# A change to a kernel

A Trainium2 kernel in raw Bass. Each change is traced through the code before it is run; then its result is given, and at the end why.

## The inputs

From the reference program:

~~~python
kernel_name = 'mk_conv_attn_hybrid_d2_conv_nchw384_r4_2e5aeb'
~~~

The reference program's inputs, by name, type and shape:

~~~text
x: float32 [32, 96, 32, 32]
L0_conv_qkv_w: float32 [96, 288]
L0_conv_proj_w: float32 [96, 96]
L0_conv_proj_b: float32 [96]
L0_conv_ln_g: float32 [96]
L0_conv_ln_b: float32 [96]
L0_conv_fc1_w: float32 [96, 384]
L0_conv_fc1_b: float32 [384]
L0_conv_fc2_w: float32 [384, 96]
L0_conv_fc2_b: float32 [96]
L1_attn_Wk: float32 [96, 96]
L1_attn_Wq: float32 [96, 96]
L1_attn_Wv: float32 [96, 96]
L1_attn_Wp: float32 [96, 96]
L1_attn_bp: float32 [96]
L1_ffn_W1: float32 [384, 96]
L1_ffn_b1: float32 [384]
L1_ffn_W2: float32 [96, 384]
L1_ffn_b2: float32 [96]
~~~

## The kernel

This version passes the check below. Parts that the changes do not touch are left out, as marked.

~~~python
import concourse.bass as bass
from concourse import mybir
from contextlib import ExitStack
import math
FP32 = mybir.dt.float32
BF16 = mybir.dt.bfloat16
U32 = mybir.dt.uint32
ALU = mybir.AluOpType
ACT = mybir.ActivationFunctionType
AX = mybir.AxisListType
BATCH, C, SIDE = 32, 96, 32
L = SIDE * SIDE
P = 128
TILES = L // P
BANK = 512
HIDDEN = 4 * C
CHUNKS = HIDDEN // P
GN_CH = C // 32
LIN_HEADS, LIN_DIM = 8, C // 8
HEADS, HD = 6, C // 6
# ... lines 21 to 24 left out
STACK = 6 * HD
GROUPS = 5
GB = BATCH // GROUPS
QB, QEPS = 128.0, 1e-5
NEG = -1.0e30
def _bcast(ap, axis, n):
    ap = ap.unsqueeze(axis)
    shape = list(ap.shape)
    shape[axis] = n
    return ap.broadcast_to(shape)
def _above(sem_wait, sem, value):
    if not isinstance(value, int) or value > 0:
        sem_wait(sem, value)
def _constants(nc, ctx):
    def sb(name, shape, dt=FP32):
        return ctx.enter_context(nc.sbuf_tensor(name, shape, dt))
    w = {}
    w["ident"] = sb("ident", [P, P])
    w["ident_bf"] = sb("ident_bf", [P, P], BF16)
    w["mask_queries"] = sb("mask_queries", [P, P], BF16)
    w["centre"] = sb("centre", [C, C])
# ... lines 46 to 48 left out
    w["wq_t"] = sb("wq_t", [C, C])
    w["fc1"] = sb("fc1", [C, HIDDEN])
    w["fc1_bias"] = sb("fc1_bias", [P, CHUNKS])
    w["fc2"] = sb("fc2", [P, CHUNKS, C])
    w["proj"] = sb("proj", [C, C])
    w["out_bias"] = sb("out_bias", [C, 1])
    w["w_attn"] = sb("w_attn", [C, 4 * C])
    w["wp"] = sb("wp", [C, C])
# ... lines 57 to 63 stand in the diff
    ctx = ExitStack()
    with ctx:
        def sb(name, shape, dt=FP32):
            return ctx.enter_context(nc.sbuf_tensor(name, shape, dt))
        def sem(name):
            return ctx.enter_context(nc.semaphore(name))
        g_fc1 = sb("g_fc1", [C, HIDDEN])
        fc1_raw = sb("fc1_raw", [C, HIDDEN])
        fc2_raw = sb("fc2_raw", [P, CHUNKS, C])
# ... lines 73 to 95 left out
        bank = [ctx.enter_context(nc.psum_tensor(f"prep{i}", [P, BANK], FP32)) for i in range(8)]
        loaded, made = sem("prep_loaded"), sem("prep_made")
        products, step = sem("prep_products"), sem("prep_step")
        gs1, gs2 = HIDDEN // GROUPS, C // GROUPS
        loads = [
# ... lines 101 to 103 left out
            (fc2_raw[:, :, :], A["L0_conv_fc2_w"].rearrange("(k p) c -> p k c", p=P)),
            (qkv3[:, 0, :], A["L1_attn_Wq"]),
            (qkv3[:, 1, :], A["L1_attn_Wk"]),
            (qkv3[:, 2, :], A["L1_attn_Wv"]),
            (w["wp"][:, :], A["L1_attn_Wp"]),
            (w1_raw[:, :, :], A["L1_ffn_W1"].rearrange("(k p) c -> p k c", p=P)),
            (w2_raw[:, :], A["L1_ffn_W2"]),
            (w["w1"][C:C + 1, :], A["L1_ffn_b1"].rearrange("(a n) -> a n", a=1)),
            (lng[:, :], A["L0_conv_ln_g"].rearrange("(n a) -> n a", a=1)),
            (lnb[:, :], A["L0_conv_ln_b"].rearrange("(n a) -> n a", a=1)),
            (fc1b[:, :], A["L0_conv_fc1_b"].rearrange("(k p) -> p k", p=P)),
# ... lines 115 to 121 stand in the diff
        with nc.Block() as block:
            @block.sync
            def _(sp):
                with nc.allow_non_contiguous_dma(reason="bias columns, once"):
                    for dst, src in loads:
                        sp.dma_start(dst, src).then_inc(loaded, 16)
                sp.wait_ge(loaded, 16 * NLOADS)
            @block.gpsimd
            def _(pool):
                def link(ins, n):
                    ins.then_inc(made, 1)
# ... lines 133 to 158 left out
            def _(dve):
                cnt = [0]
                def link(ins):
                    cnt[0] += 1
                    ins.then_inc(step, 1)
# ... lines 164 to 175 left out
                link(dve.tensor_copy(attn_raw[:, 3 * C:4 * C], w["ident"][0:C, 0:C]))
# ... lines 177 to 200 left out
                    link(dve.tensor_tensor(w["w1"][0:C, c1], z1[:, c1], n1[:, c1], ALU.subtract))
                    link(dve.tensor_scalar(z2[:, :, c2], w2_t[:, :, c2], m2[:, g:g + 1], None, ALU.is_gt))
                    link(dve.tensor_scalar(n2[:, :, c2], w2_t[:, :, c2], m2[:, g:g + 1], None, ALU.is_lt))
                    link(dve.tensor_tensor(w["w2"][:, :, c2], z2[:, :, c2], n2[:, :, c2], ALU.subtract))
            @block.tensor
            def _(pe):
# ... lines 207 to 218 left out
                for k in range(CHUNKS):
                    mm = pe.transpose(bank[7][:, k * C:(k + 1) * C], w2_raw[:, k * P:(k + 1) * P], idn[0:C, 0:C])
# ... lines 221 to 227 left out
def _pipeline(eng, body, items, stages, unroll, ahead=0):
    first = -(-(stages + 2) // unroll) * unroll
    count = (items - ahead - first) // unroll
# ... lines 231 to 242 left out
def conv_block(nc, w, x_in, x1, rows):
    with ExitStack() as ctx:
        def sb(name, shape, dt=FP32):
            return ctx.enter_context(nc.sbuf_tensor("cb_" + name, shape, dt))
        def sem(name):
            return ctx.enter_context(nc.semaphore("cb_" + name))
        X = sb("x", [C, 2, L])
        XR = sb("x_again", [C, 2, L])
        X1 = sb("x1", [C, 2, L])
# ... lines 252 to 257 left out
        SQ = sb("squares", [P, TILES, 3 * C])
        NS = sb("norm_sums", [P, TILES, 16])
        NR = sb("norm_roots", [P, 2, TILES, 16])
        VS = sb("var_sums", [P, TILES])
        VR = sb("var_roots", [P, TILES])
# ... lines 263 to 265 left out
        XN = sb("xn", [P, 2, TILES, C])
# ... lines 267 to 275 left out
        XNT = sb("xn_t", [C, L])
# ... lines 277 to 288 left out
        pq, pt, pf, po = (ctx.enter_context(nc.psum_tensor("cb_ps_" + n, [P, 2 * BANK], FP32))
                          for n in ("qkv", "turn", "hidden", "out"))
        KV, M_, G_ = po[0:C, 0:C], po[0:C, C:2 * C], po[0:C, 2 * C:2 * C + 3]
        x_loaded = [sem(f"x_loaded{i}") for i in range(2)]
        xr_loaded = [sem(f"xr_loaded{i}") for i in range(2)]
# ... lines 294 to 300 left out
        S = {n: sem(n) for n in names}
# ... lines 302 to 305 left out
            def _(sp):
                def body(i, r, lap, on):
                    if on(-1):
                        _above(sp.wait_ge, S["xs_ready"], i)
                        sp.dma_start(X[:, (r + 1) % 2, :], x_in[i + 1]).then_inc(x_loaded[(r + 1) % 2], 16)
                    if on(3):
                        _above(sp.wait_ge, S["x1_ready"], i - 4)
                        sp.dma_start(XR[:, (r + 1) % 2, :], x_in[i - 3]).then_inc(xr_loaded[(r + 1) % 2], 16)
                    if on(4):
                        sp.wait_ge(S["x1_ready"], i - 3)
                        sp.dma_start(x1[i - 4], X1[:, r, :]).then_inc(x1_stored[r], 16)
                    if on(7):
                        sp.wait_ge(S["low_ready"], i - 6)
                        sp.dma_start(rows[i - 7].rearrange("(t p) n -> p t n", p=P),
                                     PK[:, (r + 1) % 2, :, :].rearrange("p (t j) n -> p t (j n)", j=HEADS)
                                     ).then_inc(rows_stored[(r + 1) % 2], 16)
                _pipeline(sp, body, BATCH, 8, 2, ahead=1)
                for r in range(2):
                    sp.wait_ge(x1_stored[r], 16 * (BATCH // 2))
                    sp.wait_ge(rows_stored[r], 16 * (BATCH // 2))
# ... lines 326 to 504 left out
                def hidden(i, k):
                    for a in range(2):
                        if k:
                            pe.wait_ge(S["hid_ready"], 6 * (i - 2) + 2 * k + a - 1)
                        pe.matmul(pf[:, a * BANK:(a + 1) * BANK], w["fc1"][:, k * P:(k + 1) * P],
                                  XNT[:, a * BANK:(a + 1) * BANK], start=True, stop=True).then_inc(S["fc1_psum"], 1)
# ... lines 511 to 591 left out
    half = TILES // 2
# ... lines 593 to 597 left out
    half = TILES // 2
    return qb if qb < half else TILES - 1 - qb
def causal_attention(nc, w, rows, att):
    scale = C ** -0.5
# ... lines 602 to 606 left out
    SLOTS = 6
# ... lines 608 to 613 left out
    LAG = 11
# ... lines 615 to 618 left out
    with ExitStack() as ctx:
        def sb(name, shape, dt=FP32):
            return ctx.enter_context(nc.sbuf_tensor("at_" + name, shape, dt))
        def pb(name, shape, dt=FP32):
            return ctx.enter_context(nc.psum_tensor("at_ps_" + name, shape, dt))
        def sem(name):
            return ctx.enter_context(nc.semaphore("at_" + name))
# ... lines 626 to 630 left out
        QT = TURNED[:, :, 1, :, :].rearrange("p s t n -> p s (t n)")
# ... lines 632 to 641 left out
        AT = sb("att", [P, SLOTS, TILES, HD])
# ... lines 643 to 649 left out
        stored = [sem(f"stored{i}") for i in range(SLOTS)]
# ... lines 651 to 654 left out
        S = {n: sem(n) for n in names}
        src = rows.rearrange("b l (j n) -> (b l j) n", n=PACK).rearrange("(h t p) n -> h p t n", t=TILES, p=P)
        dst = att.rearrange("b l (j d) -> (b l j) d", d=HD).rearrange("(h t p) d -> h p t d", t=TILES, p=P)
        with nc.Block() as block:
            @block.sync
            def _(sp):
                def body(i, r, lap, on):
                    if on(0):
                        _above(sp.wait_ge, S["spread"], i)
                        sp.dma_start(ST[:, r, :, :], src[i]).then_inc(loaded[r], 16)
                    if on(1):
                        q = (r - 1) % SLOTS
                        if not on(0):
                            sp.wait_ge(S["spread"], i)
                        sp.dma_start_transpose(TURNED[:, q, :, :, :].rearrange("p m t n -> p (m t) n"),
                                               SPREAD[:, q, :, :, :].rearrange("p m t n -> p (m t n)")
                                               ).then_inc(turned_in[q], 16)
                    if on(6):
                        q = (r - 6) % SLOTS
                        sp.wait_ge(S["out_ready"], i - 5)
                        sp.dma_start(dst[i - 6][:, 0:HALF, :], AT[:, q, 0:HALF, :]).then_inc(stored[q], 16)
                        sp.dma_start(dst[i - 6][:, HALF:TILES, :], AT[:, q, TILES - 1:HALF - 1:-1, :]
                                     ).then_inc(stored[q], 16)
                _pipeline(sp, body, NHEADS, 7, SLOTS)
                for r in range(SLOTS):
                    sp.wait_ge(stored[r], 2 * 16 * (NHEADS // SLOTS))
# ... lines 681 to 720 left out
            def _(pe):
# ... lines 722 to 728 left out
                def turn_out(h, turned):
# ... lines 730 to 733 left out
                    for a in range(2):
                        mm = pe.transpose(bank[:, a * P:(a + 1) * P], OT[:, a * P:(a + 1) * P], w["ident"][:, :])
                    mm.then_inc(S["out_turned"], 1)
                def query_scores(h, r, lap, u):
# ... lines 738 to 742 left out
                    mm = pe.matmul(pq[:, u % QBANKS, 0:n], QT[0:STACK, slot, qb * P:(qb + 1) * P],
                                   KT[0:STACK, slot, k0:k0 + n], start=True, stop=True)
                    if k0 + n == (qb + 1) * P:
                        mm = pe.matmul(pq[:, u % QBANKS, n - P:n], w["ident_bf"][:, :], w["mask_queries"][:, :],
                                       start=False, stop=True, skip_group_check=True)
                    mm.then_inc(S["q_scores"], 1)
                def key_scores(h, slot, lands, u):
# ... lines 750 to 752 left out
                    bank_k, c0 = (slot * NU + u) % KBANKS, 0
                    for kb, q0, n in UNITS[u]:
                        mm = pe.matmul(pk[:, bank_k, c0:c0 + n * P], KT[:, slot, kb * P:(kb + 1) * P],
                                       QT[:, slot, q0 * P:(q0 + n) * P], start=(c0 == 0), stop=True,
                                       skip_group_check=True)
                        c0 += n * P
                    mm.then_inc(S["k_scores"], 1)
                def values(h, slot, v):
# ... lines 761 to 768 left out
                    c0 = 0
                    for kb, q0, n in UNITS[u]:
                        for qb in range(q0, q0 + n):
                            row, col = VW * _quarter(qb), P * (qb // HALF)
                            mm = pe.matmul(pv[row:row + VW, col:col + P], V[:, slot, kb, :],
# ... lines 774 to 777 left out
                def body(i, r, lap, on):
                    for u in range(NU):
                        if on(2):
                            for nq in range(NQ):
                                if QSTEP[nq] == u:
                                    query_scores(i - 2, r, lap, nq)
                        if u == MAX_TURN and on(3):
                            turn_max(i - 3, (r - 3) % SLOTS, not on(6))
                        back, v = 3 - (u - VALUES_LAG) // NU, (u - VALUES_LAG) % NU
                        if on(back) and v in BATCHES:
                            for x in BATCHES[v]:
                                values(i - back, (r - back) % SLOTS, x)
                        if u == OUT_TURN and on(5):
                            turn_out(i - 5, on(3))
                        back, k = 3 - (u - LAG) // NU, (u - LAG) % NU
                        if on(back):
                            key_scores(i - back, (r - back) % SLOTS, _dmas(lap, r, back, SLOTS), k)
                _pipeline(pe, body, NHEADS, 7, SLOTS)
            @block.scalar
            def _(act):
                def body(i, r, lap, on):
                    for u in range(NU):
                        back, k = 3 - (u - LAG) // NU, (u - LAG) % NU
                        if on(back):
# ... lines 802 to 807 left out
                            else:
                                _above(act.wait_ge, S["values"], NU * (h - 2) + k - DIAG + 1)
                                probs = PR[:, slot % 2, k - DIAG, :]
                            act.activation(probs, pk[:, (slot * NU + k) % KBANKS, :], ACT.Exp,
                                           scale=scale).then_inc(S["probs"], 1)
                        if u == MAX_COPY and on(3):
                            act.wait_ge(S["max_turned"], i - 2)
                            _above(act.wait_ge, max_in[(r - 5) % SLOTS], _dmas(lap, r, 5, SLOTS))
# ... lines 816 to 819 left out
                            act.dma_start(QT[STACK:STACK + 2, q, :], MT[:, q % 2, :]).then_inc(max_in[q], 16)
                        if u == OUT_COPY and on(5):
                            act.wait_ge(S["values"], NU * (i - 4))
                            act.activation(OT[:, :], pv[:, :], ACT.Copy).then_inc(S["out_copied"], 1)
                _pipeline(act, body, NHEADS, 7, SLOTS)
            @block.vector
            def _(dve):
# ... lines 827 to 830 left out
                def body(i, r, lap, on):
                    for u, (qb, k0, n) in enumerate(QUNITS):
                        if u == OUT_QUNIT and on(5):
                            q = (r - 5) % SLOTS
                            dve.wait_ge(S["out_turned"], i - 4)
                            dve.reciprocal(RC[:, :], out_ps[:, :, HD]).then_inc(S["recip"], 1)
                            dve.wait_ge(S["recip"], i - 4)
                            _above(dve.wait_ge, stored[q], 2 * _dmas(lap, r, 5 + SLOTS, SLOTS))
                            dve.tensor_tensor(AT[:, q, :, :], out_ps[:, :, 0:HD], _bcast(RC[:, :], 2, HD),
                                              ALU.mult).then_inc(S["out_ready"], 1)
                        if on(2):
                            dve.wait_ge(S["q_scores"], NQ * (i - 2) + u + 1)
                            dve.tensor_reduce(MX[:, r % 2, qb, k0 // BANK:k0 // BANK + 1], pq[:, u % QBANKS, 0:n], AX.X,
                                              ALU.max).then_inc(S["unit_max"], 1)
                    if on(2):
                        dve.wait_ge(S["unit_max"], NQ * (i - 1))
                        _above(dve.wait_ge, S["max_parts"], i - 2)
                        dve.tensor_reduce(NM[:, :], MX[:, r % 2, :, :], AX.X, ALU.max,
                                          negate=True).then_inc(S["head_max"], 1)
                        dve.wait_ge(S["head_max"], i - 1)
                        _above(dve.wait_ge, S["max_turned"], i - 3)
                        dve.tensor_copy(MP[:, r % 2, 0:TILES], NM[:, :]).then_inc(S["max_high"], 1)
                        dve.wait_ge(S["max_high"], i - 1)
# ... lines 854 to 862 stand in the diff
        def sem(name):
            return ctx.enter_context(nc.semaphore("ff_" + name))
# ... lines 865 to 1118 stand in the diff
    with ExitStack() as ctx:
        w = _constants(nc, ctx)
# ... lines 1121 to 1127 stand in the diff
def kernel(**inputs):
    import numpy as _np
    import concourse.bacc as _bacc
    from concourse import mybir as _mybir
    from concourse.bass_utils import run_bass_kernel_spmd as _run
    nc = _bacc.Bacc("TRN2", target_bir_lowering=False, num_devices=1)
    arrays, args = {}, {}
    for name in _INS:
        a = _np.ascontiguousarray(inputs[name])
        arrays[f"in_{name}_dram"] = a
        args[name] = nc.dram_tensor(f"in_{name}_dram", a.shape, _mybir.dt.from_np(a.dtype), kind="ExternalInput").ap()
    out = nc.dram_tensor("out_0_dram", (BATCH, C, SIDE, SIDE), _mybir.dt.from_np(_np.dtype("float32")),
                         kind="ExternalOutput").ap()
# ... lines 1141 to 1143 left out
~~~

## The check

Each version is built for the chip and then run in the instruction-level simulator with its race detector on. The run must end, and the outputs must be finite and agree with the reference within bounds. A version can fail by a data race, a semaphore race, a deadlock, NaN or inf, wrong values, a read of memory that it has not written, or a refusal by the build. The simulator fills memory that was never written with NaN and refuses most reads of bytes that still belong to an earlier tile.

## Change 1, to the kernel above

~~~diff
--- before.py
+++ after.py
@@ -57,7 +57,6 @@
     w["bp"] = sb("bp", [C, 1])
     w["w1"] = sb("w1", [C + 1, HIDDEN])
     w["w2"] = sb("w2", [P, CHUNKS, C])
-    w["b2"] = sb("b2", [C, 1])
     w["eps"] = sb("eps", [P, 1])
     return w
 def prepare(nc, w, A):
@@ -115,7 +114,6 @@
             (fc2b[:, :], A["L0_conv_fc2_b"].rearrange("(n a) -> n a", a=1)),
             (projb[:, :], A["L0_conv_proj_b"].rearrange("(n a) -> n a", a=1)),
             (w["bp"][:, :], A["L1_attn_bp"].rearrange("(n a) -> n a", a=1)),
-            (w["b2"][:, :], A["L1_ffn_b2"].rearrange("(n a) -> n a", a=1)),
         ]
         NLOADS = len(loads)
         MADE = 14
@@ -854,9 +852,13 @@
                         dve.tensor_tensor(MP[:, r % 2, TILES:2 * TILES], NM[:, :], MP[:, r % 2, 0:TILES],
                                           ALU.subtract).then_inc(S["max_parts"], 1)
                 _pipeline(dve, body, NHEADS, 7, SLOTS)
-def project_and_ffn(nc, w, att, x1, y_out):
+def project_and_ffn(nc, w, att, x1, x2, y_out, b2):
     LIMIT = QB - QEPS
-    REST = BATCH - GROUPS * GB
+    FULL = GROUPS * GB
+    LAG = GB
+    OUT_LAG = 2 * GB + 1
+    QP, QT = C // 3, L // 4
+    SLOTS = GB + 1
     with ExitStack() as ctx:
         def sb(name, shape, dt=FP32):
             return ctx.enter_context(nc.sbuf_tensor("ff_" + name, shape, dt))
@@ -865,254 +867,299 @@
         AR = sb("att_rows", [P, 2, TILES, C])
         X1 = sb("x1", [C, 2, L])
         AT = sb("att_t", [C, L])
-        X2 = sb("x2", [C, GB, L])
-        SQ = sb("squares", [P, TILES, C])
+        X2 = sb("x2", [C, 3, L])
+        SQ = sb("squares", [P, TILES, C + 1])
+        MINUS_HALF = sb("minus_half", [P, TILES])
         VS = sb("var_sums", [P, TILES])
-        VR = sb("var_roots", [P, TILES])
         SCALE = sb("scale", [P, TILES])
-        XN = sb("xn", [P, 2, TILES, C])
+        XN = sb("xn", [P, TILES, C])
         XNT = sb("xn_t", [C + 1, L])
-        Y1 = sb("hidden", [P, GB, CHUNKS, L])
-        Y2 = sb("ffn", [C, GB, L])
-        OUT = sb("out", [C, 2, L])
-        G1, G2 = sb("max1", [P, GB * CHUNKS]), sb("max2", [C, GB])
+        Y1 = sb("hidden", [P, SLOTS, CHUNKS, L])
+        Y2 = sb("ffn", [P, SLOTS, 3, QT])
+        XR = sb("x2_again", [P, 4, 3, QT])
+        OUT = sb("out", [P, 4, 3, QT])
+        G1, G2 = sb("max1", [P, 2, GB * CHUNKS]), sb("max2", [P, 2, GB])
         ROW = sb("row_of_ones", [1, P])
-        M1, M2 = sb("group_max1", [P, 4]), sb("group_max2", [C, 4])
+        M1, M2 = sb("group_max1", [P, GROUPS, 4]), sb("group_max2", [P, GROUPS, 4])
+        B2 = sb("b2", [P, 3])
         pt, py, pc, pf = (ctx.enter_context(nc.psum_tensor("ff_ps_" + n, [P, 2 * BANK], FP32))
                           for n in ("turn", "out", "centred", "hidden"))
         xc = pc[:, :].rearrange("p (a n) -> p a n", a=2)[:, :, 0:4 * C]
+        row_ps, spread_ps = pc[0:1, BANK - P:BANK], pc[:, 2 * BANK - 1:2 * BANK]
         a_loaded = [sem(f"att_loaded{i}") for i in range(2)]
         x_loaded = [sem(f"x1_loaded{i}") for i in range(2)]
-        stored = [sem(f"stored{i}") for i in range(2)]
-        names = ("ones_set att_turned att_copied y_done x2_ready xc_done squares var_sums var_roots scale xn_ready "
+        x2_stored = [sem(f"x2_stored{i}") for i in range(3)]
+        xr_loaded = [sem(f"x2_again_loaded{i}") for i in range(4)]
+        stored = [sem(f"stored{i}") for i in range(4)]
+        b2_loaded = sem("b2_loaded")
+        names = ("ones_set half_set att_turned att_copied y_done x2_ready xc_done squares var_sums scale xn_ready "
                  "xn_turned xnt_ready y1_psum y1_copied y1_max max1 all_max1 scale1 gelu h_ready y2_psum y2_ready "
                  "y2_max max2 all_max2 scale2 limited out_ready").split()
         S = {n: sem(n) for n in names}
-        def groups(eng, body):
-            body(0, lambda j: j, GB)
-            with eng.Fori(1, GROUPS) as g:
-                body(g, lambda j: g * GB + j, GB)
-            body(GROUPS, lambda j: GROUPS * GB + j, REST)
-        def first(g):
-            return isinstance(g, int) and g == 0
+        def quarters(dram):
+            return dram.rearrange("(b c) (q t) -> q c b t", c=QP, t=QT)
         with nc.Block() as block:
             @block.sync
             def _(sp):
-                def load(j, entry):
-                    sp.dma_start(AR[:, j % 2, :, :], att[entry].rearrange("(t p) c -> p t c", p=P)
-                                 ).then_inc(a_loaded[j % 2], 16)
-                    sp.dma_start(X1[:, j % 2, :], x1[entry]).then_inc(x_loaded[j % 2], 16)
-                def body(g, n, size):
-                    for j in range(GB):
-                        if not first(g):
-                            sp.wait_ge(S["out_ready"], n(j + 1) - GB)
-                            sp.dma_start(y_out[n(j) - GB], OUT[:, j % 2, :]).then_inc(stored[j % 2], 16)
-                        if size == GB:
-                            sp.wait_ge(S["att_turned"], n(j + 1))
-                            sp.wait_ge(S["x2_ready"], n(j + 1))
-                            load(j, n(j + 2))
-                    if size == REST:
-                        for j in range(REST):
-                            sp.wait_ge(S["x2_ready"], n(j + 1))
-                            sp.dma_start(y_out[n(j)], X2[:, j, :]).then_inc(stored[j % 2], 16)
-                load(0, 0)
-                load(1, 1)
-                groups(sp, body)
-                for r in range(2):
-                    sp.wait_ge(stored[r], 16 * (BATCH // 2))
+                def load(n):
+                    sp.dma_start(AR[:, n % 2, :, :], att[n].rearrange("(t p) c -> p t c", p=P)
+                                 ).then_inc(a_loaded[n % 2], 16)
+                    sp.dma_start(X1[:, n % 2, :], x1[n]).then_inc(x_loaded[n % 2], 16)
+                load(0)
+                load(1)
+                with nc.allow_non_contiguous_dma(reason="bias columns, once"):
+                    for q in range(4):
+                        sp.dma_start(B2[q * QP:(q + 1) * QP, :], b2.rearrange("(b c) -> c b", c=QP)
+                                     ).then_inc(b2_loaded, 16)
+                for r in range(-2, FULL + OUT_LAG):
+                    n, s = r + 2, r - OUT_LAG
+                    if n < BATCH:
+                        sp.wait_ge(S["att_turned"], n + 1)
+                        sp.wait_ge(S["x2_ready"], n + 1)
+                        if n + 2 < BATCH:
+                            load(n + 2)
+                        sp.dma_start(x2[n] if n < FULL else y_out[n], X2[:, n % 3, :]).then_inc(x2_stored[n % 3], 16)
+                    m = s + 2
+                    if 0 <= m < FULL:
+                        _above(sp.wait_ge, S["out_ready"], m - 3)
+                        sp.wait_ge(x2_stored[m % 3], 16 * (m // 3 + 1))
+                        for q in range(4):
+                            sp.dma_start(XR[q * QP:(q + 1) * QP, m % 4, :, :], quarters(x2[m])[q]
+                                         ).then_inc(xr_loaded[m % 4], 16)
+                    if s >= 0:
+                        sp.wait_ge(S["out_ready"], s + 1)
+                        for q in range(4):
+                            sp.dma_start(quarters(y_out[s])[q], OUT[q * QP:(q + 1) * QP, s % 4, :, :]
+                                         ).then_inc(stored[s % 4], 16)
+                for i in range(3):
+                    sp.wait_ge(x2_stored[i], 16 * len(range(i, BATCH, 3)))
+                for i in range(4):
+                    sp.wait_ge(stored[i], 64 * len(range(i, FULL, 4)))
             @block.tensor
             def _(pe):
                 pe.wait_ge(S["ones_set"], 2)
-                def body(g, n, size):
-                    full = size == GB
-                    def hidden(j, k):
+                def hidden(n, k):
+                    for a in range(2):
+                        _above(pe.wait_ge, S["y1_copied"], 6 * n + 2 * k + a - 1)
+                        pe.matmul(pf[:, a * BANK:(a + 1) * BANK], w["w1"][:, k * P:(k + 1) * P],
+                                  XNT[:, a * BANK:(a + 1) * BANK], start=True, stop=True).then_inc(S["y1_psum"], 1)
+                def row_of_maxima(M, g, name, all_name):
+                    pe.wait_ge(S[name], 2 * g + 1)
+                    pe.transpose(row_ps, M[:, g, 0:1], w["ident"][:, :]).then_inc(S[all_name], 1)
+                def spread_max(M, g, name, all_name):
+                    pe.wait_ge(S[name], 2 * g + 2)
+                    pe.matmul(spread_ps, ROW[:, :], M[0:1, g, 1:2], start=True, stop=True).then_inc(S[all_name], 1)
+                for r in range(-2, FULL + LAG + 1):
+                    n, m, s = r + 2, r + 1, r - LAG
+                    if 0 <= r < FULL:
+                        pe.wait_ge(S["xn_ready"], r + 1)
+                        pe.wait_ge(S["att_copied"], r + 2)
+                        for t in range(TILES):
+                            mm = pe.transpose(pt[0:C, t * P:(t + 1) * P], XN[:, t, :], w["ident"][:, :])
+                        mm.then_inc(S["xn_turned"], 1)
+                    if r >= GB and r % GB == 0 and r <= FULL:
+                        spread_max(M1, r // GB - 1, "max1", "all_max1")
+                    if 0 <= m < FULL:
+                        pe.wait_ge(S["x2_ready"], m + 1)
+                        for t in range(TILES):
+                            if t == 4 and r >= GB and r % GB == 0:
+                                pe.wait_ge(S["scale1"], 2 * (r // GB) - 1)
+                            if t == 4 and r >= OUT_LAG and r % GB == 1:
+                                pe.wait_ge(S["scale2"], 2 * (r // GB) - 3)
+                            c0 = (t // 4) * BANK + (t % 4) * C
+                            mm = pe.matmul(pc[:, c0:c0 + C], X2[:, m % 3, t * P:(t + 1) * P], w["centre"][:, :],
+                                           start=True, stop=True)
+                        mm.then_inc(S["xc_done"], 1)
+                    if 0 <= r < FULL:
+                        pe.wait_ge(S["xnt_ready"], r + 1)
+                        hidden(r, 0)
+                    if n < BATCH:
+                        pe.wait_ge(a_loaded[n % 2], 16 * (n // 2 + 1))
+                        _above(pe.wait_ge, S["att_copied"], n)
+                        for t in range(TILES):
+                            mm = pe.transpose(pt[0:C, t * P:(t + 1) * P], AR[:, n % 2, t, :], w["ident"][:, :])
+                        mm.then_inc(S["att_turned"], 1)
+                    if 0 <= r < FULL:
+                        hidden(r, 1)
+                    if n < BATCH:
+                        pe.wait_ge(S["att_copied"], n + 1)
+                        _above(pe.wait_ge, S["x2_ready"], n)
+                        _above(pe.wait_ge, S["y2_ready"], s)
                         for a in range(2):
-                            if k or j:
-                                pe.wait_ge(S["y1_copied"], 6 * n(j) + 2 * k + a - 1)
-                            pe.matmul(pf[:, a * BANK:(a + 1) * BANK], w["w1"][:, k * P:(k + 1) * P],
-                                      XNT[:, a * BANK:(a + 1) * BANK], start=True, stop=True
-                                      ).then_inc(S["y1_psum"], 1)
-                    def row_of_maxima(M, name, all_name, g):
-                        parts = M.shape[0]
-                        pe.wait_ge(S[name], 2 * g + 1)
-                        pe.transpose(pc[0:1, 0:parts], M[:, 0:1], w["ident"][0:parts, 0:parts]
-                                     ).then_inc(S[all_name], 1)
-                    def spread_max(M, name, all_name, g):
-                        parts = M.shape[0]
-                        pe.wait_ge(S[name], 2 * g + 2)
-                        pe.matmul(pc[0:parts, BANK:BANK + 1], ROW[:, 0:parts], M[0:1, 1:2], start=True, stop=True
-                                  ).then_inc(S[all_name], 1)
-                    for j in range(size + 2):
-                        if full and j >= 2:
-                            pe.wait_ge(S["xn_ready"], n(j - 1))
-                            for t in range(TILES):
-                                mm = pe.transpose(pt[0:C, t * P:(t + 1) * P], XN[:, j % 2, t, :], w["ident"][:, :])
-                            mm.then_inc(S["xn_turned"], 1)
-                        if full and 1 <= j <= size:
-                            pe.wait_ge(S["x2_ready"], n(j))
-                            for t in range(TILES):
-                                c0 = (t // 4) * BANK + (t % 4) * C
-                                mm = pe.matmul(pc[:, c0:c0 + C], X2[:, j - 1, t * P:(t + 1) * P], w["centre"][:, :],
-                                               start=True, stop=True)
-                            mm.then_inc(S["xc_done"], 1)
-                        if j < size:
-                            pe.wait_ge(a_loaded[j % 2], (g * (GB // 2) + (j // 2 + 1)) * 16)
-                            if full and j >= 2:
-                                pe.wait_ge(S["xnt_ready"], n(j - 1))
-                            for t in range(TILES):
-                                mm = pe.transpose(pt[0:C, t * P:(t + 1) * P], AR[:, j % 2, t, :], w["ident"][:, :])
-                            mm.then_inc(S["att_turned"], 1)
-                        if j == 0 and not first(g):
-                            row_of_maxima(M2, "max2", "all_max2", g - 1)
-                        if full and j >= 2:
-                            pe.wait_ge(S["xnt_ready"], n(j - 1))
-                            hidden(j - 2, 0)
-                        if j < size:
-                            pe.wait_ge(S["att_copied"], n(j + 1))
-                            if j:
-                                pe.wait_ge(S["x2_ready"], n(j))
-                            elif not first(g):
-                                pe.wait_ge(S["y2_ready"], n(0) - 1)
-                            for a in range(2):
-                                half = slice(a * BANK, (a + 1) * BANK)
-                                mm = pe.matmul(py[0:C, half], w["wp"][:, :], AT[:, half], start=True, stop=True)
-                            mm.then_inc(S["y_done"], 1)
-                        if j == 0 and not first(g):
-                            spread_max(M2, "max2", "all_max2", g - 1)
-                        if full and j >= 2:
-                            hidden(j - 2, 1)
-                            hidden(j - 2, 2)
-                    if not full:
-                        return
-                    row_of_maxima(M1, "max1", "all_max1", g)
-                    spread_max(M1, "max1", "all_max1", g)
-                    for j in range(size):
-                        if j >= 2:
-                            pe.wait_ge(S["y2_ready"], n(j - 1))
-                        banks = (py, pf)[j % 2]
+                            half = slice(a * BANK, (a + 1) * BANK)
+                            mm = pe.matmul(py[0:C, half], w["wp"][:, :], AT[:, half], start=True, stop=True)
+                        mm.then_inc(S["y_done"], 1)
+                    if 0 <= r < FULL:
+                        hidden(r, 2)
+                    if r >= 2 * GB and r % GB == 0:
+                        if m < FULL:
+                            pe.wait_ge(S["xn_ready"], m + 1)
+                        row_of_maxima(M2, r // GB - 2, "max2", "all_max2")
+                    if 0 <= s < FULL:
+                        pe.wait_ge(S["x2_ready"], min(n + 1, BATCH))
+                        _above(pe.wait_ge, S["y2_ready"], s)
                         for k in range(CHUNKS):
-                            pe.wait_ge(S["h_ready"], 3 * n(j) + k + 1)
-                            for a in range(2):
-                                half = slice(a * BANK, (a + 1) * BANK)
-                                mm = pe.matmul(banks[0:C, half], w["w2"][:, k, :], Y1[:, j, k, half], start=(k == 0),
-                                               stop=(k == CHUNKS - 1))
+                            pe.wait_ge(S["h_ready"], 3 * s + k + 1)
+                            for b in range(3):
+                                for q in range(4):
+                                    mm = pe.matmul(py[q * QP:(q + 1) * QP, b * QT:(b + 1) * QT],
+                                                   w["w2"][:, k, b * QP:(b + 1) * QP],
+                                                   Y1[:, s % SLOTS, k, q * QT:(q + 1) * QT], start=(k == 0 and b != 1),
+                                                   stop=(k == CHUNKS - 1), skip_group_check=True)
                         mm.then_inc(S["y2_psum"], 1)
-                groups(pe, body)
+                    if r % GB == GB - 1 and 0 <= r < FULL:
+                        if m < FULL:
+                            pe.wait_ge(S["xn_ready"], m + 1)
+                        row_of_maxima(M1, r // GB, "max1", "all_max1")
+                    if r >= 2 * GB and r % GB == 0:
+                        spread_max(M2, r // GB - 2, "max2", "all_max2")
             @block.scalar
             def _(act):
-                def body(g, n, size):
-                    full = size == GB
-                    for j in range(size + 2):
-                        if full and j >= 2:
-                            act.wait_ge(S["xn_turned"], n(j - 1))
-                            act.activation(XNT[0:C, :], pt[0:C, :], ACT.Copy).then_inc(S["xnt_ready"], 1)
-                        if j < size:
-                            act.wait_ge(S["att_turned"], n(j + 1))
-                            act.activation(AT[:, :], pt[0:C, :], ACT.Copy).then_inc(S["att_copied"], 1)
-                        if full and 1 <= j <= size:
-                            act.wait_ge(S["xc_done"], n(j))
-                            act.activation(SQ[:, :, :].rearrange("p (a t) c -> p a (t c)", a=2), xc,
-                                           ACT.Square).then_inc(S["squares"], 1)
-                            act.wait_ge(S["var_sums"], n(j))
-                            act.activation(VR[:, :], VS[:, :], ACT.Sqrt, bias=w["eps"][:, 0:1],
-                                           scale=1.0 / C).then_inc(S["var_roots"], 1)
-                        if full and j >= 2:
-                            for k in range(CHUNKS):
-                                for a in range(2):
-                                    act.wait_ge(S["y1_psum"], 6 * n(j - 2) + 2 * k + a + 1)
-                                    act.activation(Y1[:, j - 2, k, a * BANK:(a + 1) * BANK],
-                                                   pf[:, a * BANK:(a + 1) * BANK], ACT.Copy
-                                                   ).then_inc(S["y1_copied"], 1)
-                    if full:
-                        act.wait_ge(S["scale1"], 2 * g + 2)
-                        for j in range(size + 1):
-                            if j < size:
-                                for k in range(CHUNKS):
-                                    act.activation(Y1[:, j, k, :], Y1[:, j, k, :], ACT.Gelu,
-                                                   scale=M1[:, 3:4]).then_inc(S["gelu"], 1)
-                            if j:
-                                act.wait_ge(S["y2_psum"], n(j))
-                                act.activation(Y2[:, j - 1, :], (py, pf)[(j - 1) % 2][0:C, :], ACT.Identity, bias=w["b2"][:, 0:1]
-                                               ).then_inc(S["y2_ready"], 1)
-                groups(act, body)
+                act.wait_ge(b2_loaded, 64)
+                def copies(n, k):
+                    for a in range(2):
+                        act.wait_ge(S["y1_psum"], 6 * n + 2 * k + a + 1)
+                        act.activation(Y1[:, n % SLOTS, k, a * BANK:(a + 1) * BANK], pf[:, a * BANK:(a + 1) * BANK],
+                                       ACT.Copy).then_inc(S["y1_copied"], 1)
+                def gelu(s, k):
+                    g = s // GB
+                    act.wait_ge(S["scale1"], 2 * g + 2)
+                    act.activation(Y1[:, s % SLOTS, k, :], Y1[:, s % SLOTS, k, :], ACT.Gelu,
+                                   scale=M1[:, g, 3:4]).then_inc(S["gelu"], 1)
+                for r in range(-2, FULL + LAG + 1):
+                    n, m, s = r + 2, r + 1, r - LAG
+                    if 0 <= r < FULL:
+                        act.wait_ge(S["xn_turned"], r + 1)
+                        act.activation(XNT[0:C, :], pt[0:C, :], ACT.Copy).then_inc(S["xnt_ready"], 1)
+                    if 0 <= s - 1 < FULL:
+                        act.wait_ge(S["y2_psum"], s)
+                        _above(act.wait_ge, S["out_ready"], s - SLOTS)
+                        for b in range(3):
+                            ins = act.activation(Y2[:, (s - 1) % SLOTS, b, :], py[:, b * QT:(b + 1) * QT],
+                                                 ACT.Identity, bias=B2[:, b:b + 1])
+                        ins.then_inc(S["y2_ready"], 1)
+                    if 0 <= m < FULL:
+                        act.wait_ge(S["xc_done"], m + 1)
+                        act.activation(SQ[:, :, 0:C].rearrange("p (a t) c -> p a t c", a=2),
+                                       xc.rearrange("p a (t c) -> p a t c", c=C), ACT.Square, scale=C ** -0.5).then_inc(S["squares"], 1)
+                    if 0 <= r < FULL:
+                        copies(r, 0)
+                    if n < BATCH:
+                        act.wait_ge(S["att_turned"], n + 1)
+                        _above(act.wait_ge, S["y_done"], n)
+                        act.activation(AT[:, :], pt[0:C, :], ACT.Copy).then_inc(S["att_copied"], 1)
+                    if 0 <= r < FULL:
+                        copies(r, 1)
+                    if 0 <= s < FULL and s % GB == 0:
+                        gelu(s, 0)
+                        gelu(s, 1)
+                    if 0 <= r < FULL:
+                        copies(r, 2)
+                    if 0 <= s < FULL and s % GB == 0:
+                        gelu(s, 2)
+                    if 0 <= s + 1 < FULL and (s + 1) % GB:
+                        for k in range(CHUNKS):
+                            gelu(s + 1, k)
+            @block.gpsimd
+            def _(pool):
+                def limit(s, k):
+                    pool.wait_ge(S["gelu"], 3 * s + k + 1)
+                    pool.tensor_scalar(Y1[:, s % SLOTS, k, :], Y1[:, s % SLOTS, k, :], LIMIT, None, ALU.min
+                                       ).then_inc(S["h_ready"], 1)
+                pool.memset(MINUS_HALF[:, :], -0.5).then_inc(S["half_set"], 1)
+                pool.memset(SQ[:, :, C:C + 1], 1e-5).then_inc(S["half_set"], 1)
+                pool.wait_ge(S["half_set"], 2)
+                for r in range(-1, FULL + OUT_LAG):
+                    m, s, o = r + 1, r - LAG, r - OUT_LAG
+                    if 0 <= m < FULL:
+                        pool.wait_ge(S["var_sums"], m + 1)
+                        _above(pool.wait_ge, S["xn_ready"], m)
+                        pool.tensor_tensor(SCALE[:, :], VS[:, :], MINUS_HALF[:, :], ALU.pow).then_inc(S["scale"], 1)
+                    if o >= 0:
+                        pool.wait_ge(S["scale2"], 2 * (o // GB) + 2)
+                        pool.tensor_scalar(Y2[:, o % SLOTS, :, :], Y2[:, o % SLOTS, :, :], M2[:, o // GB, 3:4], LIMIT,
+                                           ALU.mult, ALU.min).then_inc(S["limited"], 1)
+                    if 0 <= s < FULL and s % GB == 0:
+                        for k in range(CHUNKS):
+                            limit(s, k)
+                    if 0 <= s + 1 < FULL and (s + 1) % GB:
+                        for k in range(CHUNKS):
+                            limit(s + 1, k)
             @block.vector
             def _(dve):
                 dve.memset(ROW[:, :], 1.0).then_inc(S["ones_set"], 1)
                 dve.memset(XNT[C:C + 1, :], 1.0).then_inc(S["ones_set"], 1)
-                def group_scale(g, entry, peak, maxima, M, name, all_name, scale_name):
-                    dve.wait_ge(S[peak], entry)
-                    dve.tensor_reduce(M[:, 0:1], maxima[:, :], AX.X, ALU.max).then_inc(S[name], 1)
+                dve.wait_ge(S["half_set"], 2)
+                def column_of_maxima(M, g, maxima, peak, count, name):
+                    dve.wait_ge(S[peak], count)
+                    dve.tensor_reduce(M[:, g, 0:1], maxima[:, g % 2, :], AX.X, ALU.max).then_inc(S[name], 1)
+                def max_of_row(M, g, name, all_name):
                     dve.wait_ge(S[all_name], 2 * g + 1)
-                    dve.tensor_reduce(M[0:1, 1:2], pc[0:1, 0:M.shape[0]], AX.X, ALU.max).then_inc(S[name], 1)
+                    dve.tensor_reduce(M[0:1, g, 1:2], row_ps, AX.X, ALU.max).then_inc(S[name], 1)
+                def group_scale(M, g, all_name, scale_name):
                     dve.wait_ge(S[all_name], 2 * g + 2)
-                    dve.tensor_scalar(M[:, 2:3], pc[0:M.shape[0], BANK:BANK + 1], QEPS, 1.0 / QB, ALU.add, ALU.mult
+                    dve.tensor_scalar(M[:, g, 2:3], spread_ps, QEPS, 1.0 / QB, ALU.add, ALU.mult
                                       ).then_inc(S[scale_name], 1)
                     dve.wait_ge(S[scale_name], 2 * g + 1)
-                    dve.reciprocal(M[:, 3:4], M[:, 2:3]).then_inc(S[scale_name], 1)
-                def body(g, n, size):
-                    full = size == GB
-                    def peak1(j):
-                        for k in range(CHUNKS):
-                            dve.wait_ge(S["y1_copied"], 6 * n(j) + 2 * k + 2)
-                            dve.tensor_reduce(G1[:, CHUNKS * j + k:CHUNKS * j + k + 1], Y1[:, j, k, :], AX.X,
-                                              ALU.max, apply_absolute_value=True).then_inc(S["y1_max"], 1)
-                    def output(j):
-                        dve.tensor_scalar(Y2[:, j, :], Y2[:, j, :], M2[:, 3:4], LIMIT, ALU.mult, ALU.min
-                                          ).then_inc(S["limited"], 1)
-                        dve.wait_ge(S["limited"], n(j + 1) - GB)
-                        if j >= 2:
-                            dve.wait_ge(stored[j % 2], (g * (GB // 2) + (j // 2 - GB // 2)) * 16)
-                        dve.scalar_tensor_tensor(out=OUT[:, j % 2, :], in0=Y2[:, j, :], scalar=-LIMIT,
-                                                 in1=X2[:, j, :], op0=ALU.max, op1=ALU.add
+                    dve.reciprocal(M[:, g, 3:4], M[:, g, 2:3]).then_inc(S[scale_name], 1)
+                def peak1(n, k):
+                    dve.wait_ge(S["y1_copied"], 6 * n + 2 * k + 2)
+                    c = CHUNKS * (n % GB) + k
+                    dve.tensor_reduce(G1[:, n // GB % 2, c:c + 1], Y1[:, n % SLOTS, k, :], AX.X, ALU.max,
+                                      apply_absolute_value=True).then_inc(S["y1_max"], 1)
+                for r in range(-2, FULL + OUT_LAG):
+                    n, m, s, o = r + 2, r + 1, r - LAG, r - OUT_LAG
+                    if r >= GB and r % GB == 0 and r <= FULL:
+                        max_of_row(M1, r // GB - 1, "max1", "all_max1")
+                        group_scale(M1, r // GB - 1, "all_max1", "scale1")
+                    if o >= 0 and o % GB == 0:
+                        group_scale(M2, o // GB, "all_max2", "scale2")
+                    if 0 <= s - 1 < FULL:
+                        dve.wait_ge(S["y2_ready"], s)
+                        dve.tensor_reduce(G2[:, (s - 1) // GB % 2, (s - 1) % GB:(s - 1) % GB + 1],
+                                          Y2[:, (s - 1) % SLOTS, :, :].rearrange("p b t -> p (b t)"), AX.X, ALU.max,
+                                          apply_absolute_value=True).then_inc(S["y2_max"], 1)
+                        if s % GB == 0:
+                            column_of_maxima(M2, s // GB - 1, G2, "y2_max", s, "max2")
+                    if 0 <= m < FULL:
+                        dve.wait_ge(S["squares"], m + 1)
+                        _above(dve.wait_ge, S["scale"], m)
+                        dve.tensor_reduce(VS[:, :], SQ[:, :, :], AX.X, ALU.add).then_inc(S["var_sums"], 1)
+                        dve.wait_ge(S["scale"], m + 1)
+                        _above(dve.wait_ge, S["xn_turned"], m)
+                        for a in range(2):
+                            ins = dve.tensor_tensor(XN[:, 4 * a:4 * a + 4, :],
+                                                    xc[:, a, :].rearrange("p (t c) -> p t c", c=C),
+                                                    _bcast(SCALE[:, 4 * a:4 * a + 4], 2, C), ALU.mult)
+                        ins.then_inc(S["xn_ready"], 1)
+                    if 0 <= r < FULL:
+                        peak1(r, 0)
+                        peak1(r, 1)
+                    if n < BATCH:
+                        dve.wait_ge(S["y_done"], n + 1)
+                        dve.wait_ge(x_loaded[n % 2], 16 * (n // 2 + 1))
+                        _above(dve.wait_ge, x2_stored[n % 3], 16 * (n // 3))
+                        _above(dve.wait_ge, S["xc_done"], min(n - 2, FULL))
+                        dve.scalar_tensor_tensor(out=X2[:, n % 3, :], in0=py[0:C, :], scalar=w["bp"][:, 0:1],
+                                                 in1=X1[:, n % 2, :], op0=ALU.add, op1=ALU.add
+                                                 ).then_inc(S["x2_ready"], 1)
+                    if 0 <= r < FULL:
+                        peak1(r, 2)
+                        if r % GB == GB - 1:
+                            column_of_maxima(M1, r // GB, G1, "y1_max", 3 * (r + 1), "max1")
+                    if r >= 2 * GB and r % GB == 0 and r < FULL + LAG + 1:
+                        max_of_row(M2, r // GB - 2, "max2", "all_max2")
+                    if o >= 0:
+                        dve.wait_ge(S["limited"], o + 1)
+                        dve.wait_ge(xr_loaded[o % 4], 64 * (o // 4 + 1))
+                        _above(dve.wait_ge, stored[o % 4], 64 * (o // 4))
+                        dve.scalar_tensor_tensor(out=OUT[:, o % 4, :, :], in0=Y2[:, o % SLOTS, :, :], scalar=-LIMIT,
+                                                 in1=XR[:, o % 4, :, :], op0=ALU.max, op1=ALU.add
                                                  ).then_inc(S["out_ready"], 1)
-                    if not first(g):
-                        group_scale(g - 1, n(0), "y2_max", G2, M2, "max2", "all_max2", "scale2")
-                        dve.wait_ge(S["scale2"], 2 * g)
-                    for j in range(max(size + 2, GB)):
-                        if not first(g) and j < GB:
-                            output(j)
-                        if full and 1 <= j <= size:
-                            q = (j - 1) % 2
-                            dve.wait_ge(S["squares"], n(j))
-                            dve.tensor_reduce(VS[:, :], SQ[:, :, :], AX.X, ALU.add).then_inc(S["var_sums"], 1)
-                            dve.wait_ge(S["var_roots"], n(j))
-                            dve.reciprocal(SCALE[:, :], VR[:, :]).then_inc(S["scale"], 1)
-                            dve.wait_ge(S["scale"], n(j))
-                            for a in range(2):
-                                ins = dve.tensor_tensor(XN[:, q, 4 * a:4 * a + 4, :],
-                                                        xc[:, a, :].rearrange("p (t c) -> p t c", c=C),
-                                                        _bcast(SCALE[:, 4 * a:4 * a + 4], 2, C), ALU.mult)
-                            ins.then_inc(S["xn_ready"], 1)
-                        if j < size:
-                            dve.wait_ge(S["y_done"], n(j + 1))
-                            if not first(g):
-                                dve.wait_ge(S["out_ready"], n(j + 1) - GB)
-                            dve.wait_ge(x_loaded[j % 2], (g * (GB // 2) + (j // 2 + 1)) * 16)
-                            dve.scalar_tensor_tensor(out=X2[:, j, :], in0=py[0:C, :], scalar=w["bp"][:, 0:1],
-                                                     in1=X1[:, j % 2, :], op0=ALU.add, op1=ALU.add
-                                                     ).then_inc(S["x2_ready"], 1)
-                        if full and j >= 2:
-                            peak1(j - 2)
-                    if not full:
-                        return
-                    if not first(g):
-                        for r in range(2):
-                            dve.wait_ge(stored[r], g * (16 * GB // 2))
-                    group_scale(g, 3 * n(size), "y1_max", G1, M1, "max1", "all_max1", "scale1")
-                    for j in range(size + 1):
-                        if j < size:
-                            for k in range(CHUNKS):
-                                dve.wait_ge(S["gelu"], 3 * n(j) + k + 1)
-                                dve.tensor_scalar(Y1[:, j, k, :], Y1[:, j, k, :], LIMIT, None, ALU.min
-                                                  ).then_inc(S["h_ready"], 1)
-                        if j:
-                            dve.wait_ge(S["y2_ready"], n(j))
-                            dve.tensor_reduce(G2[:, j - 1:j], Y2[:, j - 1, :], AX.X, ALU.max,
-                                              apply_absolute_value=True).then_inc(S["y2_max"], 1)
-                groups(dve, body)
 def build(nc, A, out):
     x1 = nc.dram_tensor("x_after_conv", [BATCH, C, L], FP32, kind="Internal").ap()
     rows = nc.dram_tensor("qkv_rows", [BATCH, L, HEADS * PACK], U32, kind="Internal").ap()
+    x2 = nc.dram_tensor("x_after_attention", [BATCH, C, L], FP32, kind="Internal").ap()
     att = nc.dram_tensor("attention_rows", [BATCH, L, C], FP32, kind="Internal").ap()
     x_in = A["x"].rearrange("b c h w -> b c (h w)")
     y_out = out.rearrange("b c h w -> b c (h w)")
@@ -1121,7 +1168,7 @@
         prepare(nc, w, A)
         conv_block(nc, w, x_in, x1, rows)
         causal_attention(nc, w, rows, att)
-        project_and_ffn(nc, w, att, x1, y_out)
+        project_and_ffn(nc, w, att, x1, x2, y_out, A["L1_ffn_b2"])
 _INS = ['x', 'L0_conv_qkv_w', 'L0_conv_proj_w', 'L0_conv_proj_b', 'L0_conv_ln_g', 'L0_conv_ln_b',
         'L0_conv_fc1_w', 'L0_conv_fc1_b', 'L0_conv_fc2_w', 'L0_conv_fc2_b', 'L1_attn_Wk', 'L1_attn_Wq',
         'L1_attn_Wv', 'L1_attn_Wp', 'L1_attn_bp', 'L1_ffn_W1', 'L1_ffn_b1', 'L1_ffn_W2', 'L1_ffn_b2']
~~~

### Trace

1. The hunks, in order.
- `_constants`: `w["b2"]` goes.
- `prepare`: the load of `w["b2"]` goes; `NLOADS = len(loads)` follows.
- `project_and_ffn`, constants: FULL=30, LAG=6, OUT_LAG=13, QP=32, QT=256, SLOTS=7.
- Tiles: X2 has 3 slots, Y1 7, Y2 7 (quadrant layout), XR and OUT 4. SQ has a 97th column. MINUS_HALF and B2 are new. M1 and M2 are per group, G1 and G2 double. `row_ps` and `spread_ps` lie in `pc`.
- Semaphores: x2_stored[3], xr_loaded[4], stored[4], b2_loaded, half_set; var_roots goes.
- All engine bodies are rewritten as one unrolled pipeline over r, and GpSimd joins.
- `build`: DRAM `x2` is added and b2 is passed in.

2. Space. The ff tiles in bytes: AR 6144, X1 8192, AT 4096, X2 12288, SQ 3104, XN 3072, XNT 4096, Y1 86016, Y2 21504, XR 12288, OUT 12288, small ones about 970. That is about 174,060. The printed constants add about 9,500, three constant lines being left out. The usable size is about 212,992, so roughly 29,000 remain. PSUM is still four tensors of two banks.

3. Who supplies b2? Four DMAs fill B2 partitions 0-127, each `.then_inc(b2_loaded, 16)`, and ACT waits for 64. The view `(b c) -> c b` gives channel 32b+c, as does `w["w2"][:, k, b*QP:(b+1)*QP]`. `quarters` gives `[c, b, t]` for position 256q+t, matching `Y1[..., q*QT:(q+1)*QT]`. The layouts agree.

4. Does the y2 accumulation survive `start=(k == 0 and b != 1)`? b=0 covers py columns 0-255 and b=1 columns 256-511, both in bank 0; b=2 is in bank 1. The Trainium skill's PSUM page says a start clears bits over the bank for the written quadrants, and that a matmul without it overwrites where the bit is clear. At k=0 all four b=0 starts precede b=1, so b=1 overwrites. At k=1,2 nothing starts, so both add. Outputs start at partitions 0, 32, 64, 96, which are legal column tiles. Correct.

5. Norm arithmetic. Square with scale C^-0.5 gives x²/C. Column 96 holds 1e-5, so the sum is var+eps, and `ALU.pow` by -0.5 gives the reciprocal root. GpSimd writes that column and MINUS_HALF; DVE and Pool both wait `half_set` 2. ACT writes only `SQ[:, :, 0:C]`, so the bytes are disjoint. Pool touches only SBUF.

6. First trips. r=-2: AR(0) is turned, att_copied=1, y_done=1, x2_ready=1. r=-1: PE centres m=0, ACT squares it, DVE sums, Pool makes scale 1, DVE gives xn_ready 1. r=0: PE waits xn_ready 1 and att_copied 2, then turns XN and centres m=1. Is `pc` still being read? `xn_ready` r+1 equals m, so no. The same wait covers SQ, which ACT overwrites without waiting on var_sums.

7. `pt`, `pf`, `py`. For `pt`, the XN turn waits att_copied r+2, and the AR turn follows the xnt_ready wait met for `hidden(r, 0)`. For `pf`, index i waits y1_copied i-1, which covers copy i-2 of the same half. For `py`, the projection waits x2_ready n and y2_ready s; y2 waits x2_ready n+1. So ACT's bias reads and DVE's X2 read never meet a write or each other.

8. Can `row_ps` or `spread_ps` collide in a bank with the centring? `row_ps` is columns 384-511 of bank 0, `spread_ps` column 511 of bank 1; xc uses 0-383 of each.
- r=5: PE waits xn_ready 7 and max1 1, so both readers of xc have finished.
- r=6: `spread_max` waits max1 2, so the row has been read. Centring t=0..3 writes bank 0 while DVE reads bank 1; at t=4 PE waits scale1 1, set by the reader of `spread_ps`.
- r=12: M2's row waits xn_ready 14 and max2 1; its spread waits max2 2. At r=13, t=4 waits scale2 2*2-3=1.
- r=30: M1's group 4 is spread after max1 10, then M2's group 3 row after max2 7 and its spread after max2 8. DVE issues those after its own wait on scale1 9.
- r=36: M2's last group, after max2 9. DVE read the previous spread at r=31.
ACT's Square needs xc_done, which follows the t=4 wait. This closes.

9. Slot reuse.
- Y1: copies(7) reuse slot 0 at r=7, after ACT waited y2_psum 1 in that iteration.
- Gelu in place follows scale1 2g+2, hence all peaks of the group.
- Y2: writing item s-1 waits out_ready s-7, which covers item s-8.
- X2: item n waits x2_stored 16*(n//3) and xc_done n-2. XR: item m waits out_ready m-3, covering m-4. OUT waits stored 64*(o//4).
- XN waits xn_turned m, VS waits scale m, SCALE waits xn_ready m, and AT waits y_done n.

10. Can x2_stored be met by mixed increments? SP reads x2[m] at r=m+11, when later stores on the same semaphore have been issued. Store n+3 needs X2 refilled, and DVE refills only after `x2_stored[n % 3]` counts store n in full. One store per semaphore is in flight, so 16*(m//3+1) proves that x2[m] landed. The loads and the quadruple DMAs are likewise waited in full before the next set.

11. Deadlock at r=6? The y2 matmul of s=0 needs h_ready 1..3, hence gelu(0,*), hence scale1 2. DVE gives that first in r=6, from PE's row at r=5 and spread early in r=6. ACT's copies(6,2) needs `hidden(6, 2)`, which PE issues before y2. Pool's limits at r=6 need gelu(1,2), issued at the end of ACT r=6 with no need of r=7.

12. r=12 to 14. DVE needs y2_ready 6 (ACT r=12, from PE r=11) and then gives max2 1. PE's M2 row comes after hidden(12,2), and DVE's `max_of_row` after peak1(12,2). PE spreads, and DVE scales at r=13. Pool limits item 0 and DVE outputs it with XR loaded at SP r=11. ACT at r=14 needs out_ready 1, from DVE r=13. No cycle.

13. Tail. PE and ACT run through r=36. y2 covers s=0..29 at r=6..35, and ACT's last Y2 is at r=36 with out_ready 23, from DVE r=35. DVE scales group 4 at r=37 and outputs through r=42. SP's final waits are 11, 11 and 10 stores on x2_stored, with items 30 and 31 on indices 0 and 1. Items 30 and 31 go straight to y_out, as before.

14. Same-engine reads on DVE: y2_max, y1_max and scale1/scale2 are waited before their use. Y2's ready increment sits on the last of three ACT instructions; the Trainium skill calls ACT's queue strict FIFO. The new operands have matching shapes, such as `[32, 3, 256]` in the quarter DMAs.

15. Weighing. No fault was found. The riskiest new access is the write of `spread_ps` and `row_ps` beside the centring in `pc`; the t=4 waits on scale1 and scale2 and the xn_ready waits close it. What remains is builder acceptance of GpSimd `pow` and of fp32 matmuls into column tiles, which no printed line contradicts. The forecast is a pass.

Verdict before the run: it passes the check (chance of passing: 85 in 100).

### Result

The version passed the check. It also gave the right result on a Trainium2 chip.

## Why change 1 passed

A near version failed with a data race:

~~~text
RaceCondition: Single-core race (core 0)
READ(ff_squares) without proper synchronization with prior op WRITE(ff_squares) which is Pool instruction #1915, but this READ is only synchronized with Pool instructions through #1913.
Prior Instruction I-12454 :  PL Memset out=[dt.float32@ff_squares_set+96:[[776, 128], [97, 8]]] mode=Const constant=925353388  update:S[ff_half_set]++1
Current Instruction I-12793 : DVE TensorReduce wait:S[ff_squares]>=1 out=[dt.float32@ff_var_sums_set:[[8, 128], [1, 8]]] in=[dt.float32@ff_squares_set:[[776, 128], [97, 8], [1, 97]]] op=AluOpType.add axis=AxisListType.X  update:S[ff_var_sums]++1
~~~

From that version to this one:

~~~diff
--- before.py
+++ after.py
@@ -1005,5 +1005,5 @@
                                     mm = pe.matmul(py[q * QP:(q + 1) * QP, b * QT:(b + 1) * QT],
                                                    w["w2"][:, k, b * QP:(b + 1) * QP],
-                                                   Y1[:, s % SLOTS, k, q * QT:(q + 1) * QT], start=(k == 0),
+                                                   Y1[:, s % SLOTS, k, q * QT:(q + 1) * QT], start=(k == 0 and b != 1),
                                                    stop=(k == CHUNKS - 1), skip_group_check=True)
                         mm.then_inc(S["y2_psum"], 1)
@@ -1090,4 +1090,5 @@
                 dve.memset(ROW[:, :], 1.0).then_inc(S["ones_set"], 1)
                 dve.memset(XNT[C:C + 1, :], 1.0).then_inc(S["ones_set"], 1)
+                dve.wait_ge(S["half_set"], 2)
                 def column_of_maxima(M, g, maxima, peak, count, name):
                     dve.wait_ge(S[peak], count)
~~~

The easiest place to break is the 97th column of `SQ`. ACT writes only `SQ[:, :, 0:C]`; Pool writes the rest with `pool.memset(SQ[:, :, C:C + 1], 1e-5)`. The first DVE `tensor_reduce(VS[:, :], SQ[:, :, :], ...)` reads both, and its wait on `squares` covers only ACT. Pool's `scale` increment comes after that sum, so it cannot order the first read. The added `dve.wait_ge(S["half_set"], 2)` does.

The near version lacks it. The message pairs Pool Memset I-12454, output at `ff_squares_set+96`, with DVE TensorReduce I-12793, which waits only on `S[ff_squares]>=1`. The deciding rule is the message's: a read needs synchronization with the write of every byte it takes, by whichever engine.

The other differing line is a separate hazard. The skill's PSUM page says a start clears the bits of the whole bank in the written quadrants. With `start=(k == 0)`, b=1 would clear the bits of b=0's columns in bank 0, and b=0 at k=1 would overwrite its k=0 product. With `start=(k == 0 and b != 1)`, b=1 finds clear bits and overwrites at k=0, then adds. The wrong sums of the near version are not run: the message reports only the race.

The trace in hindsight. The forecast was right. Step 5 decided it: "DVE and Pool both wait `half_set` 2" is the order that the near version lacks. Step 4 closes the other differing line with the bank-wide clear. Recounted: 174,060 bytes of ff tiles; `scale2` 2*2-3=1 at r=13; out_ready 23 at r=36; final stores 11, 11 and 10. Step 2 rested partly on three left-out constant lines. Step 15 ranked the `row_ps` and `spread_ps` writes as riskiest; their waits hold, while the near version's fault lay in step 5's column. The result settles step 15's open doubts: GpSimd `pow` and fp32 matmuls into column tiles were accepted and gave right values on the chip.

To carry over. When a change lets a second engine fill part of a tile once at the start, check that the first reader waits on that engine's increment as well as on the main producer's. When several matmul groups share a bank and quadrant, check which of them carries `start`.
